# A change to a kernel

A Trainium2 kernel in Tile for eight cores. Each change is traced through the code before it is run; then its result is given, and at the end why.

## The inputs

From the reference program:

~~~python
kernel_name = 'mk_macaron_d1_jaxref_r4_709d52'
~~~

The reference program's inputs, by name, type and shape, before any split over the cores:

~~~text
L0_attn_hidden_states: bfloat16 [1, 2048, 512]
L0_attn_Wq: bfloat16 [512, 768]
L0_attn_Wk: bfloat16 [512, 768]
L0_attn_Wv: bfloat16 [512, 768]
L0_attn_Wa: bfloat16 [512, 6]
L0_attn_Wb: bfloat16 [512, 6]
L0_attn_Wg: bfloat16 [512, 768]
L0_attn_Wo: bfloat16 [768, 512]
L0_attn_conv_q: bfloat16 [768, 4]
L0_attn_conv_k: bfloat16 [768, 4]
L0_attn_conv_v: bfloat16 [768, 4]
L0_attn_rms_w: bfloat16 [128]
L0_ffn_gate_w: bfloat16 [8, 512]
L0_ffn_gate_b: bfloat16 [8]
L0_ffn_bias: bfloat16 [8]
L0_ffn_w1: bfloat16 [8, 352, 512]
L0_ffn_b1: bfloat16 [8, 352]
L0_ffn_w2: bfloat16 [8, 512, 352]
L0_ffn_b2: bfloat16 [8, 512]
~~~

## The kernel

This version passes the check below. Parts that the changes do not touch are left out, as marked.

~~~python
import math
from contextlib import ExitStack
import ml_dtypes
import numpy as np
import concourse.bass as bass
from concourse import mybir
from concourse.libnrt import PhysicalAddress
from concourse.replica_groups import get_dma_mask_from_physical, logical_to_physical_core_id
FP32 = mybir.dt.float32
BF16 = mybir.dt.bfloat16
U32 = mybir.dt.uint32
ACT = mybir.ActivationFunctionType
ALU = mybir.AluOpType
ENG = mybir.EngineType
NC = 8
T = 256
D = 512
E = 8
H = 352
EH = E * H
NJ = EH // 128
NB = NJ // 2
W1P = ((0, 2), (2, 6), (6, 11))
W2P = ((0, 6), (6, 11))
MAGIC = 12582912.0
EPS = 1e-5
MESH = ("core_a", "core_b", "hbm")
def input_shard_spec():
    return {
        "L0_attn_hidden_states": (None, MESH, None),
        "L0_ffn_w1": ("hbm", None, ("core_a", "core_b")),
        "L0_ffn_w2": ("hbm", ("core_a", "core_b"), None),
    }
def _consts():
    bf = ml_dtypes.bfloat16
    sel = np.zeros((128, 3, 2, 128), np.float32)
    for i in range(3):
        for h in range(2):
            cols = slice(64 * h, 64 * h + 64)
            sel[2 * i + h, i, 0, cols] = 1.0
            sel[32 + 2 * i + h, i, 0, cols] = 1.0
            sel[64 + 2 * i + h, i, 1, cols] = 1.0
    selE = np.zeros((8, 2, 128), np.float32)
    for e in range(E):
        selE[e, e // 4, 32 * (e % 4) : 32 * (e % 4) + 32] = 1.0
    cf = np.zeros((128, 144), np.float32)
    cf[:, 0:128] = np.eye(128)
    pp = np.arange(128) % 64
    inv = (1.0 / 10000.0 ** ((2.0 * pp).astype(np.float32) / np.float32(128))).astype(np.float32)
    cf[:, 128] = (inv.astype(np.float64) / (2 * math.pi)).astype(np.float32)
    cf[:, 129] = math.pi / 2
    cf[:, 130] = EPS
    cf[:, 131] = -0.5
    cf[:, 136:144] = np.arange(8)
    carry = np.zeros((NC, 128, 16), np.float32)
    halo = np.zeros((NC, 24, 3), np.float32)
# ... lines 57 to 66 left out
    idb[64:128, 257] = 1.0
    return idb.astype(bf), sel.astype(bf), selE.astype(bf), cf, carry, halo.astype(bf)
def kernel(tc, ins, outs):
    nc = tc.nc
# ... lines 71 to 80 left out
    with ExitStack() as es:
        cst = es.enter_context(tc.tile_pool(name="cst", bufs=1))
        wp = es.enter_context(tc.tile_pool(name="wp", bufs=1))
        act = es.enter_context(tc.tile_pool(name="act", bufs=1))
        wk = es.enter_context(tc.tile_pool(name="wk", bufs=2))
        ps = es.enter_context(tc.tile_pool(name="ps", bufs=4, space=bass.MemoryType.PSUM))
        pst = es.enter_context(tc.tile_pool(name="pst", bufs=2, space=bass.MemoryType.PSUM))
        psy = es.enter_context(tc.tile_pool(name="psy", bufs=1, space=bass.MemoryType.PSUM))
        wes = ExitStack()
        raww = wes.enter_context(tc.tile_pool(name="raww", bufs=1))
        w1T = [wp.tile([128, 8, b - a, 128], BF16, name=f"w1T{a}") for a, b in W1P]
        w2T = [wp.tile([128, 8, b - a, 128], BF16, name=f"w2T{a}") for a, b in W2P]
        hbuf = cst.tile([24, D], BF16, name="hbuf")
        cbuf = [cst.tile([128, 8, 3 * n], FP32, name=f"cbuf{n}") for n in (2, 1)]
        every = act.tile([128, 7, 2, D], BF16, name="every")
        cce = ExitStack()
        cc = cce.enter_context(
            tc.collective(replica_groups=[list(range(8))], shared_outs=[t[:] for t in w1T + w2T] + [hbuf[:], cbuf[0][:], cbuf[1][:]], sems=8)
        )
        s_w1, s_w2, s_halo, s_carry = cc.sems[0:3], cc.sems[3:5], cc.sems[5], cc.sems[6:8]
        es.enter_context(tc.manual_schedule(engines={ENG.PE, ENG.Pool, ENG.DVE, ENG.Activation}))
        x0 = act.tile([128, 2, D], BF16, name="x0")
        xv = x_d[0].rearrange("(t p) d -> p t d", p=128)
        w1o = raww.tile([128, NB, 128], BF16, name="w1o")
        w1v = g("ffn_w1")[:, :, :].rearrange("e h d -> (e h) d").rearrange("(p j) d -> p j d", j=NB)
        idt = cst.tile([128, 258], BF16, name="idt")
        ident = idt[:, 0:128]
        nident = idt[:, 128:256]
        blk2 = idt[:, 256:258]
        w2o = raww.tile([128, 4, H], BF16, name="w2o")
        gw_n = cst.tile([8, D], BF16, name="gw_n")
        gb = cst.tile([128, 2, 8], BF16, name="gb")
        b1n = cst.tile([128, 2, NB], BF16, name="b1n")
        b2 = cst.tile([128, D], BF16, name="b2")
        cf = cst.tile([128, 144], FP32, name="cf")
        selE = cst.tile([128, 2, 128], BF16, name="selE")
        cmz = cst.tile([128, 2, 128], BF16, name="cmz")
        wz = cst.tile([128, 512], BF16, name="wz")
# ... lines 119 to 127 left out
        nhalf = cst.tile([128, 1], FP32, name="nhalf")
        nc.gpsimd.memset(nhalf[:], -0.5)
        nc.gpsimd.memset(b2[:], 0.0)
        nc.sync.dma_start(out=gw_n[:], in_=g("ffn_gate_w")[:, :])
        nc.sync.dma_start(out=gb[:, 0], in_=g("ffn_gate_b")[:].rearrange("(o e) -> o e", o=1).to_broadcast([128, 8]))
# ... lines 133 to 137 left out
        wab = cst.tile([128, 2, 4, 6], BF16, name="wab")
        cw = cst.tile([128, 3, 3, 2, 4], BF16, name="cw")
        rw = cst.tile([128, 2], BF16, name="rw")
        hsel = cst.tile([24, 3], BF16, name="hsel")
        cmask = cst.tile([128, 16], FP32, name="cmask")
        sel = cst.tile([128, 3, 2, 128], BF16, name="sel")
# ... lines 144 to 149 left out
        for b in range(2):
            nc.sync.dma_start(out=rw[64 * b : 64 * b + 64], in_=g("attn_rms_w")[:].rearrange("(p e) -> p e", e=2))
        nc.sync.dma_start(out=sel[:], in_=sel_d[:, :, :, :])
        nc.sync.dma_start(out=idt[:, 128:258], in_=id_d[:, 128:258])
        pid = nc.sync.partition_id()
        nc.sync.dma_start(out=hsel[:], in_=halo_d[bass.ds(pid, 1), :, :].rearrange("o p k -> p (o k)"))
        nc.sync.dma_start(out=cmask[:], in_=carry_d[bass.ds(pid, 1), :, :].rearrange("o p k -> p (o k)"))
        dum = cst.tile([8, 4], BF16, name="dum")
        nc.scalar.activation(dum[:, 0:1], wz[0:8, 0:1], ACT.Silu)
        class LN:
            def __init__(self, xin):
                self.xin = xin
            def bn(self):
                self.st = wk.tile([128, 6], FP32, tag="st", name="st")
                nc.vector.bn_stats(self.st[:], self.xin)
            def rest(self):
                self.mv = wk.tile([128, 2], FP32, tag="mv", name="mv")
                nc.vector.bn_aggr(self.mv[:], self.st[:])
                ve = wk.tile([128, 1], FP32, tag="ve", name="ve")
                nc.vector.tensor_scalar_add(ve[:], self.mv[:, 1:2], EPS)
                self.rs = wk.tile([128, 1], FP32, tag="rs", name="rs")
                nc.gpsimd.tensor_tensor(out=self.rs[:], in0=ve[:], in1=nhalf[:], op=ALU.pow)
            def rest_act(self):
                self.mv = wk.tile([128, 2], FP32, tag="mv", name="mv")
                nc.vector.bn_aggr(self.mv[:], self.st[:])
                sd = wk.tile([128, 1], FP32, tag="sd", name="sd")
                nc.scalar.activation(sd[:], self.mv[:, 1:2], ACT.Sqrt, bias=cf[:, 130:131])
                self.rs = wk.tile([128, 1], FP32, tag="rs", name="rs")
                nc.vector.reciprocal(self.rs[:], sd[:])
            def stats(self):
                self.bn()
                self.rest()
            def negate(self):
                self.nm = wk.tile([128, 1], FP32, tag="nm", name="nm")
                nc.vector.tensor_scalar(out=self.nm[:], in0=self.mv[:, 0:1], scalar1=-1.0, scalar2=None, op0=ALU.mult)
            def apply_act(self, xn):
                nb = wk.tile([128, 1], FP32, tag="nb", name="nb")
                nc.gpsimd.tensor_mul(nb[:], self.nm[:], self.rs[:])
                nc.scalar.activation(xn, self.xin, ACT.Identity, scale=self.rs[:, 0:1], bias=nb[:, 0:1])
            def apply(self, xn):
                nc.vector.tensor_scalar(
                    out=xn, in0=self.xin, scalar1=self.mv[:, 0:1], scalar2=self.rs[:, 0:1], op0=ALU.subtract, op1=ALU.mult
                )
        def split_hl(y, hi, lo):
            nc.scalar.copy(hi, y)
            nc.vector.tensor_sub(lo, y, hi)
        def transpose_tile(xn, dst, eng=nc.vector.tensor_copy):
            p = pst.tile([128, 1024], BF16, tag="pt", name="pt")
            for k in range(4):
                nc.tensor.transpose(p[:, k * 128 : (k + 1) * 128], xn[:, k * 128 : (k + 1) * 128], ident)
            eng(dst, p[:, 0:512].rearrange("p (k t) -> p k t", k=4))
        w1s = [raww.tile([128, b - a, 128], BF16, name=f"w1s{a}") for a, b in W1P]
        w2s = [raww.tile([128, b - a, 128], BF16, name=f"w2s{a}") for a, b in W2P]
        w2of = w2o[:].rearrange("p e h -> p (e h)")
        def share(src, own, pieces, n, eng, dst, sem):
            lo, hi = pieces[n]
            p = pst.tile([128, 1024], BF16, tag="pt", name="pt")
            for j in range(lo, hi):
                nc.tensor.transpose(p[:, (j - lo) * 128 : (j - lo + 1) * 128], src(j), ident)
            eng(own[n][:], p[:, 0 : 128 * (hi - lo)].rearrange("p (j d) -> p j d", d=128))
            inc = cc.remote_dma_broadcast_einops(dst[n][:], own[n][:], remote_sem=sem[n], repeat="R p j f -> S p R j f")
            cc.wait_inc(sem[n], inc, acquire=[dst[n][:]])
        def share_w1(n, eng):
            share(lambda j: w1o[:, j], w1s, W1P, n, eng, w1T, s_w1)
        def share_w2(n, eng):
            share(lambda j: w2of[:, j::NB], w2s, W2P, n, eng, w2T, s_w2)
        def w1block(n, k):
            j, half = n // 2, n % 2
            for t, (a, b) in zip(w1T, W1P):
                if a <= j < b:
                    return t[:, 2 * k + half, j - a]
        def w2block(n, q):
            j, half = n // 2, n % 2
            for t, (a, b) in zip(w2T, W2P):
                if a <= j < b:
                    return t[:].rearrange("p (q h) j d -> p q h j d", h=2)[:, q, half, j - a]
        gwT = cst.tile([128, 4, 8], BF16, name="gwT")
        b1T = cst.tile([128, 2, NB], FP32, name="b1T")
        def prep_small():
            p_ = pst.tile([128, 1024], BF16, tag="pt", name="pt")
            for k in range(4):
                nc.tensor.transpose(p_[:, k * 8 : k * 8 + 8], gw_n[:, k * 128 : (k + 1) * 128], ident[0:8, 0:8])
            nc.vector.tensor_copy(out=gwT[:].rearrange("p k e -> p (k e)"), in_=p_[:, 0:32])
        class Gate:
            def scores(self, xnT):
                sc = ps.tile([128, 2, 8], FP32, tag="ps", name="sc")
                for t in range(2):
                    for k in range(4):
                        nc.tensor.matmul(
                            sc[:, t], lhsT=xnT[:, k, t * 128 : (t + 1) * 128], rhs=gwT[:, k], start=(k == 0), stop=(k == 3)
                        )
                self.sc = sc
            def pick(self):
                s = wk.tile([128, 2, 8], FP32, tag="s", name="s")
                nc.vector.tensor_add(s[:], self.sc[:], gsum[:].unsqueeze(1).to_broadcast([128, 2, 8]))
                m8 = wk.tile([128, 2, 8], FP32, tag="m8", name="m8")
                i8 = wk.tile([128, 2, 8], U32, tag="i8", name="i8")
                for t in range(2):
                    nc.vector.max(m8[:, t], s[:, t])
                dd = wk.tile([128, 2, 1], FP32, tag="dd", name="dd")
                nc.vector.tensor_sub(dd[:], m8[:, :, 0:1], m8[:, :, 1:2])
                self.th = wk.tile([128, 2, 1], FP32, tag="th", name="th")
# ... lines 252 to 255 left out
            def onehot(self):
                idf = wk.tile([128, 2, 2], FP32, tag="idf", name="idf")
                nc.vector.tensor_copy(out=idf[:], in_=self.i8[:, :, 0:2])
                self.eq = wk.tile([128, 2, 2, 8], FP32, tag="eq", name="eq")
# ... lines 260 to 265 left out
                self.gg = wk.tile([128, 2, 2], FP32, tag="gg", name="gg")
# ... lines 267 to 270 left out
            def weigh(self):
                em = wk.tile([128, 2, 2, 8], FP32, tag="em", name="em")
                nc.vector.tensor_mul(em[:], self.eq[:], self.gg[:].unsqueeze(3).to_broadcast([128, 2, 2, 8]))
                nc.vector.tensor_add(cmz[:, :, 0:8], em[:, :, 0], em[:, :, 1])
            def comb(self):
                self.combT = wk.tile([128, T], BF16, tag="combT", name="combT")
                p = ps.tile([128, 1024], BF16, tag="ps", name="pc")
                for t in range(2):
                    nc.tensor.transpose(p[:, t * 128 : (t + 1) * 128], cmz[:, t], ident)
                nc.vector.tensor_copy(out=self.combT[:], in_=p[:, 0:256])
                self.cbt = act.tile([128, 2, T], BF16, tag="cbt", name="cbt")
            def bcast(self):
                p = ps.tile([128, 2, T], FP32, tag="ps", name="pb")
                for u in range(2):
                    nc.tensor.matmul(p[:, u], lhsT=selE[:, u], rhs=self.combT[:], start=True, stop=True)
                nc.vector.tensor_copy(out=self.cbt[:], in_=p[:])
        def scale_h(h, cbt, j):
            nc.vector.tensor_mul(h[:, 2 * j : 2 * j + 2], h[:, 2 * j : 2 * j + 2], cbt[:])
        phs = {}
        def up_mm(j, xnT, s=slice(0, T)):
            if j not in phs:
                phs[j] = ps.tile([128, 2, T], FP32, tag="ps", name="ph")
            for u in range(2):
                for k in range(4):
                    nc.tensor.matmul(
                        phs[j][:, u, s], lhsT=w1block(2 * j + u, k), rhs=xnT[:, k, s], start=(k == 0), stop=(k == 3)
                    )
        def up_act(j, h):
            p = phs.pop(j)
            for u in range(2):
                nc.scalar.activation(h[:, 2 * j + u], p[:, u], ACT.Silu, bias=b1T[:, u, j : j + 1])
        def down(t, h, y, lo, hi):
            for n in range(lo, hi):
                nc.tensor.matmul(
                    y[:], lhsT=h[:, n, t * 128 : (t + 1) * 128], rhs=w2block(n, slice(0, 4)), start=False, stop=(n == NJ - 1)
                )
        def bias(t, combT, y, first):
            nc.tensor.matmul(y[:], lhsT=combT[:, t * 128 : (t + 1) * 128], rhs=b2[:], start=first, stop=False)
        def warm(n):
            p = pst.tile([128, 512], FP32, tag="pt", name="pwarm")
            for _ in range(n):
                nc.tensor.matmul(p[:], lhsT=wz[:, 0:128], rhs=wz[:], start=True, stop=True)
        def warm_in(n):
            p = ps.tile([128, 512], FP32, tag="ps", name="pwarm")
            for _ in range(n):
                nc.tensor.matmul(p[:], lhsT=wz[:, 0:128], rhs=wz[:], start=True, stop=True)
        def send(oc, n, t, c):
            for arm in tc.SwitchCoreId([ENG.Pool], n=256):
# ... lines 319 to 321 left out
                if rank == 0:
                    oc.wait_entry_barrier(synchronizes=[every[:, :, t, c]])
                    oc.wait_inc(oc.sems[n], sum(bin(m).count("1") for m in masks[1:]), acquire=[every[:, :, t, c]])
                    continue
                dst = PhysicalAddress.from_phys(peers[0], node_id=arm.node_id_4)
# ... lines 327 to 334 left out
        xnT = act.tile([128, 4, T], BF16, tag="xnT", name="xnT")
        xn = [wk.tile([128, D], BF16, tag="xn", name="xn") for t in range(2)]
        h = act.tile([128, NJ, T], BF16, tag="h", name="h")
# ... lines 338 to 348 left out
        yt = [psy.tile([128, D], FP32, tag=f"y{t}", name=f"y{t}") for t in range(2)]
# ... lines 350 to 364 left out
        gsum = cst.tile([128, 8], FP32, name="gsum")
        nc.vector.tensor_add(gsum[:], gb[:, 0], gb[:, 1])
        def ldw(nm):
            t = wp.tile([128, 4, 768], BF16, name=nm)
            nc.gpsimd.dma_start(out=t[:], in_=g("attn_" + nm)[:, :].rearrange("(k p) c -> p k c", p=128))
            return t
        wk_, wq, wv, wg = ldw("Wk"), ldw("Wq"), ldw("Wv"), ldw("Wg")
        wo = wp.tile([128, 3, 2, D], BF16, name="wo")
# ... lines 373 to 394 left out
        cwf = cst.tile([128, 12, 4], FP32, name="cwf")
# ... lines 396 to 399 left out
        diag = wp.tile([128, 12, 4, 128], BF16, name="diag")
# ... lines 401 to 409 left out
        wabx = cst.tile([128, 4, 128], BF16, name="wabx")
# ... lines 411 to 414 left out
        zer = cst.tile([64, T], BF16, name="zer")
        nc.gpsimd.memset(zer[:], 0.0)
        cmT = cst.tile([128, T], BF16, name="cmT")
        nc.gpsimd.memset(cmT[:], 0.0)
        ca = cst.tile([128, 6, 9], FP32, name="ca")
        cd = cst.tile([128, 6, 9], FP32, name="cd")
        nc.gpsimd.memset(ca[:], 0.0)
        nc.gpsimd.memset(cd[:], 0.0)
        rwf = cst.tile([128, 2], FP32, name="rwf")
        nc.gpsimd.tensor_copy(out=rwf[:], in_=rw[:])
        wes.close()
        att = es.enter_context(tc.tile_pool(name="att", bufs=1, reuse_waits="tile"))
        xT = att.tile([128, 4, T + 3], BF16, name="xT")
        xn2 = att.tile([128, 2, D], BF16, name="xn2")
        x1h = act.tile([128, 2, D], BF16, name="x1h")
        x1l = act.tile([128, 2, D], BF16, name="x1l")
        y0, y1 = yt
        bias(1, gt.combT, y1, False)
        bias(0, gt.combT, y0, False)
        down(1, h, y1, 0, NJ)
        ln = LN(y1[:])
        ln.stats()
        ln.negate()
        ln.apply_act(xn2[:, 1])
        inc = cc.remote_dma_broadcast_einops(
            hbuf[:], xn2[125:128, 1], remote_sem=s_halo, repeat="R p f -> S (R p) f"
        )
        cc.wait_inc(s_halo, inc, acquire=[hbuf[:]])
        down(0, h, y0, 0, 16)
        transpose_tile(xn2[:, 1], xT[:, :, 3 + 128 : 3 + 256])
        split_hl(y1[:], x1h[:, 1], x1l[:, 1])
        down(0, h, y0, 16, NJ)
        ln = LN(y0[:])
        ln.stats()
        raw = att.tile([128, 12, T + 3], BF16, name="raw")
        srcs = [c for i in range(3) for c in ((wk_, 256 * i), (wq, 256 * i), (wv, 256 * i), (wv, 256 * i + 1))]
        def proj(grp, lo, hi, eng):
            p = ps.tile([128, 512], FP32, tag="ps", name="pr")
            n = hi - lo
            pv = p[:, 0 : 3 * n].rearrange("p (c n) -> p c n", c=3)
            for u in range(3):
                w, off = srcs[3 * grp + u]
                end = 256 * (off // 256 + 1)
                for k in range(4):
                    nc.tensor.matmul(pv[:, u], lhsT=w[:, k, off:end:2], rhs=xT[:, k, lo:hi], start=(k == 0), stop=(k == 3))
            dst = raw[:, 3 * grp : 3 * grp + 3, lo:hi]
            if eng == "act":
                nc.scalar.copy(dst, pv)
            else:
                nc.vector.tensor_copy(out=dst, in_=pv)
        sg = att.tile([128, 3, 2, T], BF16, name="sg")
        def gate(i, t):
            s = slice(128 * t, 128 * t + 128)
            p = ps.tile([128, 2, 128], FP32, tag="ps", name="pg")
            for e in range(2):
                for k in range(4):
                    nc.tensor.matmul(
                        p[:, e],
                        lhsT=wg[:, k, 256 * i + e : 256 * (i + 1) : 2],
                        rhs=xT[:, k, 3 + 128 * t : 131 + 128 * t],
                        start=(k == 0),
                        stop=(k == 3),
                    )
            nc.scalar.activation(sg[:, i, :, s], p[:], ACT.Silu)
        split_hl(y0[:], x1h[:, 0], x1l[:, 0])
        proj(0, 131, 259, "act")
        proj(1, 131, 259, "act")
        ln.apply(xn2[:, 0])
        proj(2, 131, 259, "act")
        gate(0, 1)
        transpose_tile(xn2[:, 0], xT[:, :, 3:131])
        proj(3, 131, 259, "act")
        p = ps.tile([128, 4, 4], FP32, tag="ps", name="phl")
        for k in range(4):
            nc.tensor.matmul(p[:, k, 0:3], lhsT=hbuf[:, k * 128 : (k + 1) * 128], rhs=hsel[:], start=True, stop=True)
        nc.vector.tensor_copy(out=xT[:, :, 0:3], in_=p[:, :, 0:3])
        gate(1, 1)
        csb = att.tile([128, 3, 2, T], BF16, name="csb")
        pk = [att.tile([128, 3 * n], FP32, name=f"pk{n}") for n in (2, 1)]
        rs_ = {}
        hh = act.tile([128, NJ * T], BF16, tag="h", name="hh")
        mm = hh[:, 0 : 12 * T].rearrange("p (m i e t) -> p m i e t", m=2, i=3, e=2)
        loc = att.tile([128, 3, 2, T], FP32, name="loc")
        vv = att.tile([128, 3, 2, T], BF16, name="vv")
        def conv(c, p, start, stop):
            for k in range(4):
                nc.tensor.matmul(
                    p, lhsT=diag[:, c, k], rhs=raw[:, c, k : k + T], start=start and k == 0, stop=stop and k == 3
                )
        def angle(i):
            p = ps.tile([128, 512], FP32, tag="ps", name="pd")
            conv(4 * i, p[:, 0:T], True, False)
            conv(4 * i + 1, p[:, 0:T], False, True)
            u = wk.tile([128, T], FP32, tag="u", bufs=3, name="u")
            nc.scalar.activation(u[:], p[:, 0:T], ACT.Copy, scale=cf[:, 128:129])
            return u
        def reduce_angle(i, u):
            kk = wk.tile([128, T], FP32, tag="kk", name="kk")
            nc.vector.tensor_scalar_add(kk[:], u[:], MAGIC)
            r = wk.tile([128, T], FP32, tag="r", bufs=3, name="r")
            nc.vector.scalar_tensor_tensor(
                out=r[:], in0=kk[:], scalar=MAGIC, in1=u[:], op0=ALU.subtract, op1=ALU.subtract
            )
            rs_[i] = r
        def trig(i):
            r = rs_[i]
            ra = wk.tile([128, T], FP32, tag="ra", name="ra")
            nc.scalar.activation(ra[:], r[:], ACT.Abs)
            nc.scalar.activation(csb[:, i, 1], r[:], ACT.Sin, scale=-2 * math.pi)
            nc.scalar.activation(csb[:, i, 0], ra[:], ACT.Sin, scale=-2 * math.pi, bias=cf[:, 129:130])
        def vconv(i):
            p = ps.tile([128, 2, T], FP32, tag="ps", name="pv")
            for e in range(2):
                conv(4 * i + 2 + e, p[:, e], True, True)
            return p
        def mix(i):
            for m in range(2):
                nc.vector.tensor_mul(mm[:, m, i], vv[:, i], csb[:, i, m].unsqueeze(1).to_broadcast([128, 2, T]))
        def write(i):
            p = ps.tile([128, 2, T], FP32, tag="ps", name="pw")
            nc.tensor.matmul(p[:, 0], lhsT=ident, rhs=mm[:, 0, i, 0], start=True, stop=False)
            nc.tensor.matmul(p[:, 0], lhsT=nident, rhs=mm[:, 1, i, 1], start=False, stop=True)
            nc.tensor.matmul(p[:, 1], lhsT=ident, rhs=mm[:, 0, i, 1], start=True, stop=False)
            nc.tensor.matmul(p[:, 1], lhsT=ident, rhs=mm[:, 1, i, 0], start=False, stop=True)
            return p
        def scan(i, p, a, es_=(0, 1)):
            for e in es_:
                nc.vector.tensor_tensor_scan(loc[:, i, e], a[:, 0], p[:, e], initial=0.0, op0=ALU.mult, op1=ALU.add)
        def decay(i, tag):
            p = psy.tile([128, 2, T], FP32, tag=tag, name="pdc")
            nc.tensor.matmul(p[:, 0], lhsT=sel[:, i, 0], rhs=abT[:], start=True, stop=True)
            nc.tensor.matmul(p[:, 1], lhsT=sel[:, i, 1], rhs=abT[:], start=True, stop=True)
            be = wk.tile([128, T], BF16, tag="be", bufs=3, name="be")
            nc.scalar.copy(be[:], p[:, 1])
            a = wk.tile([128, 1, T], FP32, tag="alS", bufs=3, name="alS")
            nc.scalar.copy(a[:, 0], p[:, 0])
            return a, be
        def strength(i, p, be):
            nc.vector.tensor_mul(vv[:, i], p[:], be[:].unsqueeze(1).to_broadcast([128, 2, T]))
        for e in range(2):
            nc.gpsimd.tensor_scalar(out=wo[:, :, e], in0=wo[:, :, e], scalar1=rwf[:, e : e + 1], scalar2=None, op0=ALU.mult)
        proj(0, 0, 131, "act")
        pab = ps.tile([128, T], FP32, tag="ps", name="pab")
        for k in range(4):
            nc.tensor.matmul(pab[:], lhsT=wabx[:, k], rhs=xT[:, k, 3:], start=(k == 0), stop=(k == 3))
        th = att.tile([128, T], FP32, name="tha")
        nc.scalar.activation(th[:], pab[:], ACT.Tanh, scale=0.5)
        proj(1, 0, 131, "act")
        al32 = att.tile([128, T], FP32, name="al32")
        nc.vector.tensor_scalar(out=al32[:], in0=th[:], scalar1=0.5, scalar2=0.5, op0=ALU.mult, op1=ALU.add)
        abT = att.tile([128, T], BF16, name="abT")
        nc.vector.tensor_copy(out=abT[:], in_=al32[:])
        nc.vector.tensor_sub(abT[32:64], al32[32:64], abT[32:64])
        u0 = angle(0)
        proj(2, 0, 131, "act")
        d0, be0 = decay(0, "y1")
        reduce_angle(0, u0)
        cum32 = att.tile([64, T], FP32, name="cum32")
        nc.vector.tensor_tensor_scan(cum32[:], al32[0:64], zer[:], initial=1.0, op0=ALU.mult, op1=ALU.add)
        trig(0)
        nc.vector.tensor_copy(out=cmT[0:64], in_=cum32[:])
        nc.gpsimd.tensor_sub(cmT[32:64], cum32[32:64], cmT[32:64])
        v0 = vconv(0)
        u1 = angle(1)
        strength(0, v0, be0)
        mix(0)
        proj(3, 0, 131, "act")
        reduce_angle(1, u1)
        w0 = write(0)
        trig(1)
        d1, be1 = decay(1, "y0")
        scan(0, w0, d0)
        v1 = vconv(1)
        u2 = angle(2)
        strength(1, v1, be1)
        mix(1)
        d2, be2 = decay(2, "y1")
        v2 = vconv(2)
        pc3 = pst.tile([128, 512], FP32, tag="pt", name="pc3")
        for i in range(3):
            nc.tensor.matmul(pc3[:, i : i + 1], lhsT=sel[:, i, 0], rhs=cmT[:, T - 1 : T], start=True, stop=True)
        reduce_angle(2, u2)
        w1_ = write(1)
        trig(2)
        nc.scalar.copy(pk[0][:, 4:6], pc3[:, 0:2])
        nc.scalar.copy(pk[1][:, 2:3], pc3[:, 2:3])
        strength(2, v2, be2)
        scan(1, w1_, d1, (0,))
        mix(2)
        scan(1, w1_, d1, (1,))
        gate(2, 1)
        gate(0, 0)
        w2_ = write(2)
        locv = loc[:].rearrange("p i e t -> p (i e) t")
        def share_tail(g):
            lo, hi = ((0, 4), (4, 6))[g]
            nc.vector.tensor_copy(out=pk[g][:, 0 : hi - lo], in_=locv[:, lo:hi, T - 1])
            inc = cc.remote_dma_broadcast_einops(cbuf[g][:], pk[g][:], remote_sem=s_carry[g], repeat="R p f -> S p R f")
            cc.wait_inc(s_carry[g], inc, acquire=[cbuf[g][:]])
        share_tail(0)
        scan(2, w2_, d2)
        gate(1, 0)
        gate(2, 0)
        share_tail(1)
        pal = []
        def decays(lo, hi):
            pa = ps.tile([128, 2, T], FP32, tag="ps", name="pcm")
            for i in range(lo, hi):
                nc.tensor.matmul(pa[:, i - lo], lhsT=sel[:, i, 0], rhs=cmT[:], start=True, stop=True)
                pal.append(pa[:, i - lo])
        decays(0, 2)
        decays(2, 3)
        nc.scalar.activation(dum[:, 1:2], sg[0:8, 2, 1, 0:1], ACT.Sqrt, scale=0.0)
        yo = []
        for t in range(2):
            y = psy.tile([128, D], FP32, tag=f"y{t}", name=f"yo{t}")
            nc.tensor.matmul(y[:], lhsT=ident, rhs=x1h[:, t], start=True, stop=False)
            nc.tensor.matmul(y[:], lhsT=ident, rhs=x1l[:, t], start=False, stop=False)
            yo.append(y)
        warm(1)
        cr = att.tile([128, 6, 9], FP32, name="cr")
        def state(g):
            lo, hi = ((0, 4), (4, 6))[g]
            n = hi - lo
            nc.vector.tensor_mul(
                cd[:, lo:hi, 1:9],
                cbuf[g][:, :, 0:n].rearrange("p r c -> p c r"),
                cmask[:, 0:8].unsqueeze(1).to_broadcast([128, n, 8]),
            )
            nc.vector.tensor_tensor(
                out=ca[:, lo:hi, 1:9].rearrange("p (i e) r -> p i e r", e=2),
                in0=cbuf[g][:, :, n : n + n // 2].rearrange("p r c -> p c r").unsqueeze(2).to_broadcast([128, n // 2, 2, 8]),
                in1=cmask[:, 8:16].unsqueeze(1).unsqueeze(1).to_broadcast([128, n // 2, 2, 8]),
                op=ALU.max,
            )
            nc.vector.tensor_tensor_scan(
                cr[:, lo:hi].rearrange("p c r -> p (c r)"),
                ca[:, lo:hi].rearrange("p c r -> p (c r)"),
                cd[:, lo:hi].rearrange("p c r -> p (c r)"),
                initial=0.0,
                op0=ALU.mult,
                op1=ALU.add,
            )
        ot = att.tile([128, 3, 2, T], BF16, name="ot")
        sq = hh[:, 12 * T : 18 * T].rearrange("p (i e t) -> p i e t", i=3, e=2)
        og = att.tile([128, 3, 2, T], BF16, name="og")
        rbS = att.tile([128, 2, 128], BF16, name="rbS")
        def fix(i):
            for e in range(2):
                c = 2 * i + e
                nc.vector.scalar_tensor_tensor(
                    out=ot[:, i, e], in0=pal[i], scalar=cr[:, c, 8:9], in1=loc[:, i, e], op0=ALU.mult, op1=ALU.add
                )
        def norm(i, p):
            nc.scalar.activation(sq[:, i], ot[:, i], ACT.Square)
            for t in range(2):
                for e in range(2):
                    nc.tensor.matmul(
                        p[:, t], lhsT=sq[:, i, e, t * 128 : (t + 1) * 128], rhs=blk2, start=(e == 0), stop=(e == 1)
                    )
        def root(p, n):
            ms = wk.tile([128, n, 2, 2], FP32, tag=f"ms{n}", name="ms")
            nc.scalar.activation(ms[:], p, ACT.Sqrt, scale=1.0 / 128, bias=cf[:, 130:131])
            return ms
        def invert(ms, n):
            r = wk.tile([128, n, 2, 2], BF16, tag=f"r{n}", name="r")
            with nc.allow_low_precision(reason="bf16 operand of the output projection"):
                nc.vector.reciprocal(r[:], ms[:])
            rx = wk.tile([128, n, 2, 2, 64], BF16, tag=f"rx{n}", name="rx")
            nc.vector.tensor_copy(out=rx[:], in_=r[:].unsqueeze(4).to_broadcast([128, n, 2, 2, 64]))
            ptiles = []
            for t in range(2):
                if t * n % 2 == 0:
                    p = ps.tile([128, 512], FP32, tag="ps", name="prb")
                v = p[:, t * (2 - n) * 128 : (t * (2 - n) + n) * 128].rearrange("p (n t) -> p n t", n=n)
                for i in range(n):
                    nc.tensor.matmul(
                        v[:, i], lhsT=rx[:, i, t].rearrange("p h f -> p (h f)"), rhs=ident, start=True, stop=True
                    )
                ptiles.append(v)
            return ptiles
        def norm_mul(lo, hi, t, b):
            o = og[:, lo:hi, :, t * 128 : (t + 1) * 128]
            nc.vector.tensor_mul(o, o, b.unsqueeze(2).to_broadcast([128, hi - lo, 2, 128]))
        def oproj(i, t):
            for e in range(2):
                nc.tensor.matmul(
                    yo[t][:], lhsT=og[:, i, e, t * 128 : (t + 1) * 128], rhs=wo[:, i, e], start=False, stop=(i + e == 3)
                )
        x2 = act.tile([128, 2, D], FP32, name="x2")
        xnT = act.tile([128, 4, T], BF16, tag="xnT", name="xnT2")
        xn = [wk.tile([128, D], BF16, tag="xn", name="xn") for t in range(2)]
        state(0)
        fix(0)
        nc.gpsimd.tensor_mul(og[:, 0], ot[:, 0], sg[:, 0])
        q01 = pst.tile([128, 2, 2, 2], FP32, tag="pt", name="pss")
        norm(0, q01[:, 0])
        warm_in(1)
        fix(1)
        nc.gpsimd.tensor_mul(og[:, 1], ot[:, 1], sg[:, 1])
        norm(1, q01[:, 1])
        m01 = root(q01[:], 2)
        warm_in(4)
        state(1)
        cce.close()
        fix(2)
        q2 = pst.tile([128, 2, 2], FP32, tag="pt", name="pss2")
        rb01 = invert(m01, 2)
        norm(2, q2[:])
        warm_in(3)
        nc.vector.tensor_mul(og[:, 2], ot[:, 2], sg[:, 2])
        m2 = root(q2[:].unsqueeze(1), 1)
        nc.scalar.copy(rbS[:], rb01[1])
        norm_mul(0, 2, 0, rb01[0])
        rb2 = invert(m2, 1)
        oproj(0, 0)
        oproj(1, 0)
        norm_mul(0, 2, 1, rbS[:])
        for t in range(2):
            norm_mul(2, 3, t, rb2[t])
        oproj(2, 0)
        for i in range(3):
            oproj(i, 1)
        lns = [LN(yo[t][:]) for t in range(2)]
        lns[0].bn()
        lns[0].rest_act()
        lns[0].apply(xn[0][:])
        lns[1].bn()
        warm(4)
        x3 = act.tile([128, 2, D], BF16, name="x3")
        h = act.tile([128, NJ, T], BF16, tag="h", name="h2")
        transpose_tile(xn[0], xnT[:, :, 0:128])
        lns[1].rest_act()
        nc.scalar.activation(dum[:, 2:3], lns[1].mv[0:8, 0:1], ACT.Silu)
        lns[1].apply(xn[1][:])
        NF = 4
        for j in range(NF):
# ... lines 752 to 764 left out
        for j in range(NF, NB):
            up_mm(j, xnT)
            up_act(j, h)
            if j < NF + 2:
                nc.scalar.copy(x2[:, j - NF], yo[j - NF][:])
            if j == 5:
                gt.comb()
# ... lines 772 to 784 left out
        def finish_part(n, t, c, y):
            nc.vector.tensor_add(x3[:, t, c], y[:, c], x2[:, t, c])
            send(oc, n, t, c)
            nc.scalar.dma_start(out=ov[t][:, 0, c], in_=x3[:, t, c])
            nc.sync.dma_start(out=ov[t][:, 1:8, c], in_=every[:, :, t, c])
        y0 = psy.tile([128, D], FP32, tag="y0", name="y0")
# ... lines 791 to 793 left out
        y1 = psy.tile([128, D], FP32, tag="y1", name="y1")
        y1b = ps.tile([128, D], FP32, tag="ps", name="y1b")
# ... lines 796 to 809 left out
~~~

## The check

Each version is built for the chip and then run in the instruction-level simulator with its race detector on. The run must end, and the outputs must be finite and agree with the reference within bounds. A version can fail by a data race, a semaphore race, a deadlock, NaN or inf, wrong values, a read of memory that it has not written, or a refusal by the build. The simulator fills memory that was never written with NaN and refuses most reads of bytes that still belong to an earlier tile. Tile gives a tile its slot at its first write; tiles of one tag take their slots in the order in which the code first writes them, while other ready work may be reordered; a deadlock over slots is found when the kernel is built. The race detector takes semaphore waits and drains, with what follows from them, as order. Queue order serves between TensorE's matmuls and transposes, except in the row-tile case below; on another engine it does not order a compute instruction's write after an earlier compute instruction's read, whatever the distance. It also counts as data races, when nothing orders them, two engines on one PSUM bank and 32-partition quadrant, reads included; two matmuls from different row tiles of one tiling mode into one bank and quadrant; and two Pool instructions in which different Q7 cores both read or both write the same 16 partitions, the cores being counted from each operand's start partition. A wait on an engine's compute instruction covers its earlier compute instructions. Most reads of SBUF or PSUM bytes last written under another tensor's name are refused, padding included.

## Change 1, to the kernel above

~~~diff
--- before.py
+++ after.py
@@ -50,7 +50,7 @@
     cf[:, 128] = (inv.astype(np.float64) / (2 * math.pi)).astype(np.float32)
     cf[:, 129] = math.pi / 2
     cf[:, 130] = EPS
-    cf[:, 131] = -0.5
+    cf[:, 132] = 1.0 / cf[:, 128]
     cf[:, 136:144] = np.arange(8)
     carry = np.zeros((NC, 128, 16), np.float32)
     halo = np.zeros((NC, 24, 3), np.float32)
@@ -91,13 +91,13 @@
         w1T = [wp.tile([128, 8, b - a, 128], BF16, name=f"w1T{a}") for a, b in W1P]
         w2T = [wp.tile([128, 8, b - a, 128], BF16, name=f"w2T{a}") for a, b in W2P]
         hbuf = cst.tile([24, D], BF16, name="hbuf")
-        cbuf = [cst.tile([128, 8, 3 * n], FP32, name=f"cbuf{n}") for n in (2, 1)]
+        cbuf = [cst.tile([128, 8, 3], FP32, name=f"cbuf{n}") for n in range(3)]
         every = act.tile([128, 7, 2, D], BF16, name="every")
         cce = ExitStack()
         cc = cce.enter_context(
-            tc.collective(replica_groups=[list(range(8))], shared_outs=[t[:] for t in w1T + w2T] + [hbuf[:], cbuf[0][:], cbuf[1][:]], sems=8)
+            tc.collective(replica_groups=[list(range(8))], shared_outs=[t[:] for t in w1T + w2T] + [hbuf[:]] + [t[:] for t in cbuf], sems=9)
         )
-        s_w1, s_w2, s_halo, s_carry = cc.sems[0:3], cc.sems[3:5], cc.sems[5], cc.sems[6:8]
+        s_w1, s_w2, s_halo, s_carry = cc.sems[0:3], cc.sems[3:5], cc.sems[5], cc.sems[6:9]
         es.enter_context(tc.manual_schedule(engines={ENG.PE, ENG.Pool, ENG.DVE, ENG.Activation}))
         x0 = act.tile([128, 2, D], BF16, name="x0")
         xv = x_d[0].rearrange("(t p) d -> p t d", p=128)
@@ -169,13 +169,6 @@
                 nc.vector.tensor_scalar_add(ve[:], self.mv[:, 1:2], EPS)
                 self.rs = wk.tile([128, 1], FP32, tag="rs", name="rs")
                 nc.gpsimd.tensor_tensor(out=self.rs[:], in0=ve[:], in1=nhalf[:], op=ALU.pow)
-            def rest_act(self):
-                self.mv = wk.tile([128, 2], FP32, tag="mv", name="mv")
-                nc.vector.bn_aggr(self.mv[:], self.st[:])
-                sd = wk.tile([128, 1], FP32, tag="sd", name="sd")
-                nc.scalar.activation(sd[:], self.mv[:, 1:2], ACT.Sqrt, bias=cf[:, 130:131])
-                self.rs = wk.tile([128, 1], FP32, tag="rs", name="rs")
-                nc.vector.reciprocal(self.rs[:], sd[:])
             def stats(self):
                 self.bn()
                 self.rest()
@@ -448,7 +441,7 @@
         ln.stats()
         raw = att.tile([128, 12, T + 3], BF16, name="raw")
         srcs = [c for i in range(3) for c in ((wk_, 256 * i), (wq, 256 * i), (wv, 256 * i), (wv, 256 * i + 1))]
-        def proj(grp, lo, hi, eng):
+        def proj(grp, lo, hi):
             p = ps.tile([128, 512], FP32, tag="ps", name="pr")
             n = hi - lo
             pv = p[:, 0 : 3 * n].rearrange("p (c n) -> p c n", c=3)
@@ -457,11 +450,7 @@
                 end = 256 * (off // 256 + 1)
                 for k in range(4):
                     nc.tensor.matmul(pv[:, u], lhsT=w[:, k, off:end:2], rhs=xT[:, k, lo:hi], start=(k == 0), stop=(k == 3))
-            dst = raw[:, 3 * grp : 3 * grp + 3, lo:hi]
-            if eng == "act":
-                nc.scalar.copy(dst, pv)
-            else:
-                nc.vector.tensor_copy(out=dst, in_=pv)
+            nc.scalar.activation(raw[:, 3 * grp : 3 * grp + 3, lo:hi], pv, ACT.Copy, scale=cf[:, 128:129])
         sg = att.tile([128, 3, 2, T], BF16, name="sg")
         def gate(i, t):
             s = slice(128 * t, 128 * t + 128)
@@ -477,20 +466,19 @@
                     )
             nc.scalar.activation(sg[:, i, :, s], p[:], ACT.Silu)
         split_hl(y0[:], x1h[:, 0], x1l[:, 0])
-        proj(0, 131, 259, "act")
-        proj(1, 131, 259, "act")
+        proj(0, 131, 259)
+        proj(1, 131, 259)
         ln.apply(xn2[:, 0])
-        proj(2, 131, 259, "act")
+        proj(2, 131, 259)
         gate(0, 1)
-        transpose_tile(xn2[:, 0], xT[:, :, 3:131])
-        proj(3, 131, 259, "act")
         p = ps.tile([128, 4, 4], FP32, tag="ps", name="phl")
         for k in range(4):
             nc.tensor.matmul(p[:, k, 0:3], lhsT=hbuf[:, k * 128 : (k + 1) * 128], rhs=hsel[:], start=True, stop=True)
         nc.vector.tensor_copy(out=xT[:, :, 0:3], in_=p[:, :, 0:3])
-        gate(1, 1)
+        transpose_tile(xn2[:, 0], xT[:, :, 3:131])
+        proj(3, 131, 259)
         csb = att.tile([128, 3, 2, T], BF16, name="csb")
-        pk = [att.tile([128, 3 * n], FP32, name=f"pk{n}") for n in (2, 1)]
+        pk = [att.tile([128, 3], FP32, name=f"pk{n}") for n in range(3)]
         rs_ = {}
         hh = act.tile([128, NJ * T], BF16, tag="h", name="hh")
         mm = hh[:, 0 : 12 * T].rearrange("p (m i e t) -> p m i e t", m=2, i=3, e=2)
@@ -505,15 +493,14 @@
             p = ps.tile([128, 512], FP32, tag="ps", name="pd")
             conv(4 * i, p[:, 0:T], True, False)
             conv(4 * i + 1, p[:, 0:T], False, True)
-            u = wk.tile([128, T], FP32, tag="u", bufs=3, name="u")
-            nc.scalar.activation(u[:], p[:, 0:T], ACT.Copy, scale=cf[:, 128:129])
-            return u
+            kk = wk.tile([128, T], FP32, tag="kk", bufs=3, name="kk")
+            nc.scalar.activation(kk[:], p[:, 0:T], ACT.Copy, bias=MAGIC)
+            return p, kk
         def reduce_angle(i, u):
-            kk = wk.tile([128, T], FP32, tag="kk", name="kk")
-            nc.vector.tensor_scalar_add(kk[:], u[:], MAGIC)
+            p, kk = u
             r = wk.tile([128, T], FP32, tag="r", bufs=3, name="r")
             nc.vector.scalar_tensor_tensor(
-                out=r[:], in0=kk[:], scalar=MAGIC, in1=u[:], op0=ALU.subtract, op1=ALU.subtract
+                out=r[:], in0=kk[:], scalar=MAGIC, in1=p[:, 0:T], op0=ALU.subtract, op1=ALU.subtract
             )
             rs_[i] = r
         def trig(i):
@@ -545,7 +532,7 @@
             nc.tensor.matmul(p[:, 0], lhsT=sel[:, i, 0], rhs=abT[:], start=True, stop=True)
             nc.tensor.matmul(p[:, 1], lhsT=sel[:, i, 1], rhs=abT[:], start=True, stop=True)
             be = wk.tile([128, T], BF16, tag="be", bufs=3, name="be")
-            nc.scalar.copy(be[:], p[:, 1])
+            nc.scalar.activation(be[:], p[:, 1], ACT.Copy, scale=cf[:, 132:133])
             a = wk.tile([128, 1, T], FP32, tag="alS", bufs=3, name="alS")
             nc.scalar.copy(a[:, 0], p[:, 0])
             return a, be
@@ -553,20 +540,20 @@
             nc.vector.tensor_mul(vv[:, i], p[:], be[:].unsqueeze(1).to_broadcast([128, 2, T]))
         for e in range(2):
             nc.gpsimd.tensor_scalar(out=wo[:, :, e], in0=wo[:, :, e], scalar1=rwf[:, e : e + 1], scalar2=None, op0=ALU.mult)
-        proj(0, 0, 131, "act")
+        proj(0, 0, 131)
         pab = ps.tile([128, T], FP32, tag="ps", name="pab")
         for k in range(4):
             nc.tensor.matmul(pab[:], lhsT=wabx[:, k], rhs=xT[:, k, 3:], start=(k == 0), stop=(k == 3))
         th = att.tile([128, T], FP32, name="tha")
         nc.scalar.activation(th[:], pab[:], ACT.Tanh, scale=0.5)
-        proj(1, 0, 131, "act")
+        proj(1, 0, 131)
         al32 = att.tile([128, T], FP32, name="al32")
         nc.vector.tensor_scalar(out=al32[:], in0=th[:], scalar1=0.5, scalar2=0.5, op0=ALU.mult, op1=ALU.add)
         abT = att.tile([128, T], BF16, name="abT")
         nc.vector.tensor_copy(out=abT[:], in_=al32[:])
         nc.vector.tensor_sub(abT[32:64], al32[32:64], abT[32:64])
         u0 = angle(0)
-        proj(2, 0, 131, "act")
+        proj(2, 0, 131)
         d0, be0 = decay(0, "y1")
         reduce_angle(0, u0)
         cum32 = att.tile([64, T], FP32, name="cum32")
@@ -578,64 +565,19 @@
         u1 = angle(1)
         strength(0, v0, be0)
         mix(0)
-        proj(3, 0, 131, "act")
+        proj(3, 0, 131)
         reduce_angle(1, u1)
         w0 = write(0)
         trig(1)
-        d1, be1 = decay(1, "y0")
-        scan(0, w0, d0)
-        v1 = vconv(1)
-        u2 = angle(2)
-        strength(1, v1, be1)
-        mix(1)
-        d2, be2 = decay(2, "y1")
-        v2 = vconv(2)
-        pc3 = pst.tile([128, 512], FP32, tag="pt", name="pc3")
-        for i in range(3):
-            nc.tensor.matmul(pc3[:, i : i + 1], lhsT=sel[:, i, 0], rhs=cmT[:, T - 1 : T], start=True, stop=True)
-        reduce_angle(2, u2)
-        w1_ = write(1)
-        trig(2)
-        nc.scalar.copy(pk[0][:, 4:6], pc3[:, 0:2])
-        nc.scalar.copy(pk[1][:, 2:3], pc3[:, 2:3])
-        strength(2, v2, be2)
-        scan(1, w1_, d1, (0,))
-        mix(2)
-        scan(1, w1_, d1, (1,))
-        gate(2, 1)
-        gate(0, 0)
-        w2_ = write(2)
         locv = loc[:].rearrange("p i e t -> p (i e) t")
         def share_tail(g):
-            lo, hi = ((0, 4), (4, 6))[g]
-            nc.vector.tensor_copy(out=pk[g][:, 0 : hi - lo], in_=locv[:, lo:hi, T - 1])
+            nc.vector.tensor_copy(out=pk[g][:, 0:2], in_=locv[:, 2 * g : 2 * g + 2, T - 1])
             inc = cc.remote_dma_broadcast_einops(cbuf[g][:], pk[g][:], remote_sem=s_carry[g], repeat="R p f -> S p R f")
             cc.wait_inc(s_carry[g], inc, acquire=[cbuf[g][:]])
-        share_tail(0)
-        scan(2, w2_, d2)
-        gate(1, 0)
-        gate(2, 0)
-        share_tail(1)
-        pal = []
-        def decays(lo, hi):
-            pa = ps.tile([128, 2, T], FP32, tag="ps", name="pcm")
-            for i in range(lo, hi):
-                nc.tensor.matmul(pa[:, i - lo], lhsT=sel[:, i, 0], rhs=cmT[:], start=True, stop=True)
-                pal.append(pa[:, i - lo])
-        decays(0, 2)
-        decays(2, 3)
-        nc.scalar.activation(dum[:, 1:2], sg[0:8, 2, 1, 0:1], ACT.Sqrt, scale=0.0)
-        yo = []
-        for t in range(2):
-            y = psy.tile([128, D], FP32, tag=f"y{t}", name=f"yo{t}")
-            nc.tensor.matmul(y[:], lhsT=ident, rhs=x1h[:, t], start=True, stop=False)
-            nc.tensor.matmul(y[:], lhsT=ident, rhs=x1l[:, t], start=False, stop=False)
-            yo.append(y)
-        warm(1)
+        pal = {}
         cr = att.tile([128, 6, 9], FP32, name="cr")
         def state(g):
-            lo, hi = ((0, 4), (4, 6))[g]
-            n = hi - lo
+            lo, hi, n = 2 * g, 2 * g + 2, 2
             nc.vector.tensor_mul(
                 cd[:, lo:hi, 1:9],
                 cbuf[g][:, :, 0:n].rearrange("p r c -> p c r"),
@@ -701,33 +643,78 @@
                 nc.tensor.matmul(
                     yo[t][:], lhsT=og[:, i, e, t * 128 : (t + 1) * 128], rhs=wo[:, i, e], start=False, stop=(i + e == 3)
                 )
+        d1, be1 = decay(1, "y0")
+        pc3 = pst.tile([128, 512], FP32, tag="pt", name="pc3")
+        for i in range(3):
+            nc.tensor.matmul(pc3[:, i : i + 1], lhsT=sel[:, i, 0], rhs=cmT[:, T - 1 : T], start=True, stop=True)
+        for i in range(3):
+            nc.scalar.copy(pk[i][:, 2:3], pc3[:, i : i + 1])
+        scan(0, w0, d0)
+        share_tail(0)
+        v1 = vconv(1)
+        u2 = angle(2)
+        strength(1, v1, be1)
+        mix(1)
+        d2, be2 = decay(2, "y1")
+        pa = psy.tile([128, T], FP32, tag="y0", name="pc0")
+        nc.tensor.matmul(pa[:], lhsT=sel[:, 0, 0], rhs=cmT[:], start=True, stop=True)
+        pal[0] = pa[:]
+        v2 = vconv(2)
+        reduce_angle(2, u2)
+        state(0)
+        fix(0)
+        w1_ = write(1)
+        trig(2)
+        nc.gpsimd.tensor_mul(og[:, 0], ot[:, 0], sg[:, 0])
+        scan(1, w1_, d1, (0,))
+        strength(2, v2, be2)
+        mix(2)
+        scan(1, w1_, d1, (1,))
+        gate(0, 0)
+        gate(1, 1)
+        w2_ = write(2)
+        share_tail(1)
+        q01 = pst.tile([128, 2, 2, 2], FP32, tag="pt", name="pss")
+        norm(0, q01[:, 0])
+        scan(2, w2_, d2)
+        gate(1, 0)
+        gate(2, 1)
+        gate(2, 0)
+        share_tail(2)
+        nc.scalar.activation(dum[:, 1:2], sg[0:8, 2, 1, 0:1], ACT.Sqrt, scale=0.0)
+        pa = ps.tile([128, 2, T], FP32, tag="ps", name="pcm")
+        for i in (1, 2):
+            nc.tensor.matmul(pa[:, i - 1], lhsT=sel[:, i, 0], rhs=cmT[:], start=True, stop=True)
+            pal[i] = pa[:, i - 1]
+        yo = []
+        for t in range(2):
+            y = psy.tile([128, D], FP32, tag=f"y{t}", name=f"yo{t}")
+            nc.tensor.matmul(y[:], lhsT=ident, rhs=x1h[:, t], start=True, stop=False)
+            nc.tensor.matmul(y[:], lhsT=ident, rhs=x1l[:, t], start=False, stop=False)
+            yo.append(y)
+        warm_in(1)
         x2 = act.tile([128, 2, D], FP32, name="x2")
         xnT = act.tile([128, 4, T], BF16, tag="xnT", name="xnT2")
         xn = [wk.tile([128, D], BF16, tag="xn", name="xn") for t in range(2)]
-        state(0)
-        fix(0)
-        nc.gpsimd.tensor_mul(og[:, 0], ot[:, 0], sg[:, 0])
-        q01 = pst.tile([128, 2, 2, 2], FP32, tag="pt", name="pss")
-        norm(0, q01[:, 0])
-        warm_in(1)
+        state(1)
         fix(1)
         nc.gpsimd.tensor_mul(og[:, 1], ot[:, 1], sg[:, 1])
         norm(1, q01[:, 1])
         m01 = root(q01[:], 2)
-        warm_in(4)
-        state(1)
+        warm_in(3)
+        state(2)
         cce.close()
         fix(2)
         q2 = pst.tile([128, 2, 2], FP32, tag="pt", name="pss2")
+        norm(2, q2[:])
         rb01 = invert(m01, 2)
-        norm(2, q2[:])
         warm_in(3)
         nc.vector.tensor_mul(og[:, 2], ot[:, 2], sg[:, 2])
         m2 = root(q2[:].unsqueeze(1), 1)
         nc.scalar.copy(rbS[:], rb01[1])
         norm_mul(0, 2, 0, rb01[0])
+        oproj(0, 0)
         rb2 = invert(m2, 1)
-        oproj(0, 0)
         oproj(1, 0)
         norm_mul(0, 2, 1, rbS[:])
         for t in range(2):
@@ -737,15 +724,14 @@
             oproj(i, 1)
         lns = [LN(yo[t][:]) for t in range(2)]
         lns[0].bn()
-        lns[0].rest_act()
+        lns[0].rest()
         lns[0].apply(xn[0][:])
         lns[1].bn()
         warm(4)
         x3 = act.tile([128, 2, D], BF16, name="x3")
         h = act.tile([128, NJ, T], BF16, tag="h", name="h2")
         transpose_tile(xn[0], xnT[:, :, 0:128])
-        lns[1].rest_act()
-        nc.scalar.activation(dum[:, 2:3], lns[1].mv[0:8, 0:1], ACT.Silu)
+        lns[1].rest()
         lns[1].apply(xn[1][:])
         NF = 4
         for j in range(NF):
~~~

### Trace

1. The diff, hunk by hunk.
 - `_consts`: `cf[:, 131]` goes and `cf[:, 132] = 1.0 / cf[:, 128]` comes.
 - `cbuf` becomes three [128, 8, 3] tiles, with `sems=9` and `s_carry = cc.sems[6:9]`.
 - `rest_act` is removed.
 - `proj` loses `eng` and evacuates with `ACT.Copy, scale=cf[:, 128:129]`.
 - `phl` moves before `transpose_tile(xn2[:, 0], ...)`, and the early `gate(1, 1)` goes.
 - `pk` becomes three [128, 3] tiles.
 - `angle`/`reduce_angle` keep PSUM tile `p` (tag "ps"), and `kk` gets bufs=3.
 - `decay` scales `be` by `cf[:, 132:133]`.
 - The body from `decay(1, "y0")` on is reordered. It gets three `share_tail`/`state` groups, a "y0" tile `pc0`, and `pal` as a dict.
 - `rb01`, `norm(2)`, `oproj(0, 0)` and the warm-ups move.
 - The tail uses `rest()`, and the Silu dummy goes.

2. Constants. `pp` runs 0..63. At 0, `cf[:, 128]` is 1/(2π) = 0.159 and column 132 is 6.28. At 63, 10000^(126/128) is about 8660, so column 128 is 1.8e-5 and column 132 about 5.4e4. Both are finite. No printed line reads column 131, since `rest` uses `nhalf` from its own memset. Parts of `_consts` and the load of `cf` are left out; `cf[:, 128:131]` was already read from the same tile.

3. Does scaling every `raw` channel change values? `conv` multiplies by `diag[:, c, k]`. If those blocks are diagonal, as the name says (the fill is left out), a per-partition factor passes through. The angle channels arrive already scaled, as `u` was. The v channels carry a factor c, and `strength` multiplies by `be`, which carries 1/c on the same partition. The factors cancel, and bf16 keeps relative precision at 1.8e-5. Values hold on that footing.

4. The angle. `kk` is p + MAGIC, rounded once in fp32 by the scale-and-bias step that the Trainium skill's ScalarE page describes as one fused multiply-add. Then r = (kk − MAGIC) − p, the same sign as before. `scalar_tensor_tensor` has `kk` in SBUF and `p[:, 0:T]` in PSUM, one PSUM tensor input, which the PSUM page of the Trainium skill allows. Legal.

5. Do the longer-lived "ps" tiles deadlock four slots? First writes from `vconv(0)` to `invert(m01, 2)`: pv0, pd1, pr3, pw0, pv1, pd2, pv2, pw1, pg(0,0), pg(1,1), pw2, pg(1,0), pg(2,1), pg(2,0), pcm, warm, warm, prb, prb.
 - pv1 needs pv0: `strength(0, v0, be0)` is earlier in the code.
 - pd2 can take pd1's slot: `reduce_angle(1, u1)` is earlier.
 - pw1 needs pw0: `scan(0, w0, d0)` is earlier.
 - pg(1,1) needs pd2: `reduce_angle(2, u2)` is earlier.
 - pw2 needs pv2: `strength(2, v2, be2)` is earlier.
 - pcm can take pw2's slot: `scan(2, w2_, d2)` is earlier.
 - For the second prb: `fix(1)` and `fix(2)`, the readers of pcm, are both earlier.

 Every release precedes the claim, so no cycle forms here.

6. Tags "y0" and "y1" with one slot each. "y0": pdc(1), pc0, yo0. pdc(1) is read by the two ACT copies inside `decay`; pc0 is read by `fix(0)`, which precedes yo0. "y1": pdc(0), pdc(2), yo1, the first two drained inside `decay`. For "pt": pc3, q01, q2, then pwarm. `root(q01[:], 2)` precedes the claim of q01's slot. Closed.

7. The carries. For g = 0, `pk[0][:, 0:2]` takes `locv[:, 0:2, T-1]` after `scan(0, ...)`, and `pk[0][:, 2:3]` comes from pc3 just before. For g = 1 the columns are 2:4, and for g = 2 they are 4:6 after `scan(2, ...)`. `state(g)` has n = 2, so it reads `cbuf[g][:, :, 0:2]` and `[:, :, 2:3]`, inside width 3. Each group has its own semaphore, `s_carry[0..2]` = sems 6, 7, 8, and `cc.wait_inc` acquires `cbuf[g]`. `state(0)` follows `share_tail(0)`. Shapes and semaphores agree.

8. The moved `phl` writes `xT[:, :, 0:3]` and the transpose writes 3:131. `proj(3, 131, 259)` reads 131..258, written by the t = 1 transpose. `gate(i, 0)` and `proj(.., 0, 131)` come after both. No early read here.

9. The gates, each of which writes only one time half: `s = slice(128 * t, 128 * t + 128)`, then `nc.scalar.activation(sg[:, i, :, s], p[:], ACT.Silu)`. Who writes `sg[:, 0]` before its first reader? The reader is `nc.gpsimd.tensor_mul(og[:, 0], ot[:, 0], sg[:, 0])`, which spans [128, 2, 256]: both e and all 256 columns.
 - `gate(0, 1)` is early and writes `sg[:, 0, :, 128:256]`.
 - `gate(0, 0)` writes `sg[:, 0, :, 0:128]`. Its new place is after `scan(1, w1_, d1, (1,))`.
 - The new order is `state(0)`, `fix(0)`, `w1_ = write(1)`, `trig(2)`, the `og[:, 0]` multiply, `scan(1, .., (0,))`, `strength(2)`, `mix(2)`, `scan(1, .., (1,))`, and only then `gate(0, 0)`.

 In the before version `gate(0, 0)` stood well ahead of that multiply. Now the read comes first in the code.

10. Could dependency tracking or another writer close it? Dependencies follow code order, so the multiply is a read with no earlier writer for columns 0:128, and `gate(0, 0)` becomes a write that has to follow that read. `gate` is defined after `sg`, and no left-out lines lie between its definition and the multiply; the only earlier call is `gate(0, 1)`. No memset of `sg` is printed there. `sg` is a fresh tile of pool `att`, opened after `wes.close()`, so its bytes are either never written or still those of a `raww` tile such as `w1o` or `w2s`. Either is a refused or NaN read. Half of `sg[:, 0]`, 2 × 128 columns on all 128 partitions, is affected on every schedule.

11. The other multiplies: `og[:, 1]` follows `gate(1, 1)` and `gate(1, 0)`, and `og[:, 2]` follows `gate(2, 1)` and `gate(2, 0)`. Only i = 0 is wrong. `norm(0)` reads `ot[:, 0]`, written by `fix(0)`, so it is sound. In the tail, `rest()` writes `mv` and `rs` before `apply` reads them; the removed dummy Silu fed nothing printed.

12. Weighing: the printed slots, semaphores and values hold as far as they can be followed. The Pool read of `sg[:, 0, :, 0:128]` before its only writer is certain on every schedule, and comes before any NaN could reach an output. The forecast is a failure as a read of memory not written under that tile.

Verdict before the run: it reads memory that it has not written, or goes out of bounds (chance of passing: 3 in 100).

### Result

The version read memory that it had not written, or went out of bounds.

~~~text
concourse.bass_interp.WorkerFailure: Worker process crashed during simulation: 1 (exit code 1), 5 (exit code 1), 6 (exit code 1), 7 (exit code 1)
Worker 1 raised RuntimeError: Attempt to read data for sbuf tensor sg_593 (id: 95) accessed memory that's potentially conflicting with
- w2s6_189 (line 195, id: 40)
(The other workers' errors are in this exception's `raised`, and on stderr.)
~~~

## Trying a fix

Steps 9 and 10 found it: `sg_593` (id 95) is `sg`, its half-row before `gate(0, 0)`, and `w2s6_189` (line 195, id 40) is the `raww` tile `w2s6` whose bytes those are. Moving the multiply below that gate leaves every PSUM claim in place.

~~~diff
--- before.py
+++ after.py
@@ -666,5 +666,4 @@
         w1_ = write(1)
         trig(2)
-        nc.gpsimd.tensor_mul(og[:, 0], ot[:, 0], sg[:, 0])
         scan(1, w1_, d1, (0,))
         strength(2, v2, be2)
@@ -672,4 +671,5 @@
         scan(1, w1_, d1, (1,))
         gate(0, 0)
+        nc.gpsimd.tensor_mul(og[:, 0], ot[:, 0], sg[:, 0])
         gate(1, 1)
         w2_ = write(2)
~~~

Both halves of `sg[:, 0]` are now written before the multiply. `norm(0)` reads only `ot[:, 0]`, and the first reader of `og[:, 0]` is the much later `norm_mul`. No tile, PSUM claim or semaphore count changes, and the multiply stays ahead of `share_tail(1)`. The remaining risk is a fault that the crash hid: the unprinted load of `cf` column 132, the values of the scaled `raw`, or a race in the reordered tail. A pass is likely. Chance of passing: 86 in 100.

The patched version passed the check.

The run confirms that the order of these two calls was the only fault the check finds; the patched version was not run on a chip. The patch cures the fault. The other two `og` multiplies already follow both of their gates, so no other place needs mending.

## Why change 1 failed

The rule is the check's: most reads of SBUF or PSUM bytes last written under another tensor's name are refused, this one among them. Tile orders accesses as the code issues them, so a read placed before its writer does not wait for that writer. Before change 1, `gate(0, 0)` stood ahead of the multiply. By the code, a chip would multiply half of `ot[:, 0]` by whatever bytes lay there, among them those of `w2s6` that the message names (not run).

The trace in hindsight. The forecast was right. Steps 9 and 10 decided it, and both hold.

Step 10 left open whether the bytes were never written or belonged to a `raww` tile; the message settles it for worker 1 as a `raww` tile.

Step 3 rested on the left-out fill of `diag`, and step 2 on left-out lines of `_consts` and the left-out load of `cf`. The patched version passed with the scaling, the three carry groups, the order of the slot claims and the moved `phl` unchanged, so those doubts of steps 2 to 8 closed within the check's bounds.

To carry over. When a reordering moves a reader of a tile earlier or a writer later, list every call that fills a part of what is read and check that each stands before the read in the code, especially where a helper fills one half per call.
